# A change to a kernel

A Trainium2 kernel in raw Bass. Each change is traced through the code before it is run; then its result is given, and at the end why.

## The inputs

The reference program's inputs, by name, type and shape:

~~~text
x: float32 [128, 128, 128]
adj: float32 [128, 128, 128]
L0_gnn_W: float32 [128, 128]
L0_gnn_b: float32 [128]
L0_ffn_Wr: float32 [128, 8]
L0_ffn_br: float32 [8]
L0_ffn_ln_g: float32 [8, 128]
L0_ffn_ln_b: float32 [8, 128]
L0_ffn_W1: float32 [8, 128, 512]
L0_ffn_b1: float32 [8, 512]
L0_ffn_W2: float32 [8, 512, 128]
L0_ffn_b2: float32 [8, 128]
~~~

## The kernel

This version passes the check below. Parts that the changes do not touch are left out, as marked.

~~~python
# ... lines 1 to 8 stand in the diff
P = 128
EPS = 1e-5
TINY = 1.2e-38
WSCALE = 64.0
GPU = 4
# ... lines 14 to 21 stand in the diff
    if not isinstance(count, int) or count > 0:
        eng.wait_ge(sem, count)
class Time:
    def __init__(self, ring, i, k, active):
        self.ring, self.i, self.k, self.active = ring, i, k, active
    def unit(self, stage):
        m, r = self.i + (self.k - stage) // self.ring, (self.k - stage) % self.ring
        return self.ring * m + r, m, r
def steps(eng, ring, units, last_stage, step, start_round=None):
    def one(i, k, active):
        if k == 0 and start_round:
            start_round(i)
        step(Time(ring, i, k, active))
    def peeled(t):
        one(t // ring, t % ring, [0 <= t - s < units for s in range(last_stage + 1)])
    for t in range(2 * ring):
        peeled(t)
    with eng.Fori(2, units // ring) as i:
        for k in range(ring):
# ... lines 41 to 56 stand in the diff
    B, N, D = x.shape
    E, _, H = w1.shape
    HJ = H // P
    TOKENS = B * N
# ... lines 61 to 78 stand in the diff
    rows_u = rows[0:TOKENS, :].rearrange("(u c n) f -> u n c f", c=GPU, n=P)
    rows_c = rows[0:TOKENS, :].rearrange("(c n) f -> n c f", n=P)
    out_rows = out.rearrange("b n d -> (b n) d")
    with ExitStack() as ctx:
        def sb(name, shape, dt=F32, where=ctx):
# ... lines 84 to 90 stand in the diff
        iota_e = sb("iota_e", [P, B, E], BF16)
        ident_h = sb("ident_h", [P, P], F16)
# ... lines 93 to 96 left out
        gnn_w_in = sb("gnn_w_in", [P, P])
        gnn_v = sb("gnn_v", [P, P])
# ... lines 99 to 126 stand in the diff
            pair_rows = sb("pair_rows", [P, RING_A, GPU, 2 * D], where=a)
            adjT = sb("adjT", [P, 3, UW], where=a)
# ... lines 129 to 160 left out
        tiles_end = sb("tiles_end", [P, PAIRS])
# ... lines 162 to 166 left out
        based = onehot[:, :, :].rearrange("p q c -> p (q c)")[:, 0:ROUNDS * LISTS].rearrange(
            "p (n s) -> p n s", n=ROUNDS)
# ... lines 169 to 192 stand in the diff
        small_ld = sem("small_ld")
        w1_ld, w2_ld = ([sem(f"{n}_ld{half}") for half in range(2)] for n in ("w1", "w2"))
# ... lines 195 to 201 stand in the diff
         xnT_ok, lg_ps, lg_ok) = (sem("a_" + n) for n in (
# ... lines 203 to 224 stand in the diff
                eng.wait_ge(rows_st[r], 16 * ((UNITS - r + RING_A - 1) // RING_A))
        @block.sync
        def _(sp):
            def step(t):
# ... lines 229 to 252 left out
            sp.wait_ge(consts, CONSTS)
            sp.dma_start(rows[TOKENS:TOKENS + 1, :], zero_row[:, :]).then_inc(pad_st, 16)
            sp.wait_ge(wab_ok, 1)
            sp.dma_start(rows_c[:, :, 2 * D:2 * D + 2], wab[:, :, :]).then_inc(wab_st, 16)
            sp.wait_ge(pad_st, 16)
# ... lines 258 to 264 stand in the diff
            pool.memset(ident[:, :], 0.0).then_inc(ident_ok, 1)
# ... lines 266 to 271 stand in the diff
            pool.wait_ge(pool_ok, 2)
            def step(t):
# ... lines 274 to 290 left out
            def const(ins):
                ins.then_inc(consts, 1)
# ... lines 293 to 295 left out
            const(pool.affine_select(out=before[:, :], in_=before[:, :], compare_op=ALU.is_gt, fill=0.0,
                                     base=0, pattern=[[1, P]], channel_multiplier=-1))
            const(pool.memset(keep[:, :, 0], 0.0))
            const(pool.memset(ones_b[:, :], 1.0))
            for ap, pattern, base, per_row in ((iota_q, [[1, PAIRS], [0, B]], 0, 0),
# ... lines 301 to 319 stand in the diff
                made[0] += 1
                ins.then_inc(pool_link, 1)
                pool.wait_ge(pool_link, made[0])
            s = {n: t[:, :] for n, t in sm.items()}
            pool.wait_ge(share_ok, 1)
            then(pool.tensor_tensor(s["w2"], s["e"], s["w1"], ALU.mult))
            pool.tensor_tensor(s["t1"], s["first"], s["w1"], ALU.mult)
            then(pool.tensor_tensor(s["t2"], s["first"], s["w2"], ALU.mult))
# ... lines 328 to 330 left out
            pool.tensor_tensor(wab[:, :, 1], s["w1"], s["t2"], ALU.add).then_inc(wab_ok, 1)
            pool.wait_ge(list_ok, 1)
# ... lines 333 to 371 stand in the diff
                act.dma_start(dst, src).then_inc(loaded, 16)
            small(gnn_w_in[:, :], gnn_w, gnn_ld)
# ... lines 374 to 395 stand in the diff
                    ge(act, xs_ok, u + 1)
                    ge(act, agg_ps, u - 1)
                    for c in range(GPU):
                        last = act.activation(xd[:, r % 2, c], x_in[:, r, c], ACT.Identity,
                                              bias=nms[:, r % 2, c:c + 1], scale=xs[:, r % 2, c:c + 1])
# ... lines 401 to 414 left out
                if t.active[2]:
# ... lines 416 to 418 left out
                    act.activation(aggT[:, r % 2], bank[2][:, :], ACT.Copy).then_inc(agg_ok, 1)
                if t.active[STAT2 + 1]:
                    u, m, r = t.unit(STAT2 + 1)
# ... lines 422 to 428 stand in the diff
                if t.active[7]:
                    u, m, r = t.unit(7)
                    ge(act, xnT_ps, u + 1)
# ... lines 432 to 452 stand in the diff
                    if c % DVE_STEP != DVE_STEP - 1:
                        if c >= 8 or not isinstance(n, int):
                            act.wait_ge(acc_ps, WB * n + (c - 7))
                        act.activation(hi_step[:, c % 8], iota_hi[:, :], ACT.Sign,
                                       bias=sm["step_bias"][:, bass.ds(WB * n + c, 1)]).then_inc(step_ok, 1)
# ... lines 458 to 509 stand in the diff
                if t.active[0]:
                    u, m, r = t.unit(0)
# ... lines 512 to 543 left out
                if t.active[7]:
# ... lines 545 to 548 left out
                    for c in range(GPU):
                        last = pe.transpose(bank[6][:, c * P:(c + 1) * P], pair_rows[:, r, c, 0:D], ident[:, :])
                    last.then_inc(xnT_ps, 1)
# ... lines 552 to 562 stand in the diff
                      stop=True).then_inc(prefix_ps, 1)
            pe.wait_ge(rank_ok, 1)
# ... lines 565 to 567 left out
            with pe.Fori(0, ROUNDS // 2) as n2:
                for half in range(2):
                    n = 2 * n2 + half
                    pe.wait_ge(acc_used, n + 1)
                    for c in range(WB):
                        pe.wait_ge(hot_ok, WB * n + (c + 1))
                        if c % DVE_STEP != DVE_STEP - 1:
                            pe.wait_ge(step_ok, ACT_STEPS * n + (c - c // DVE_STEP + 1))
# ... lines 576 to 639 stand in the diff
            dve.tensor_reduce(gnn_u[:, 0:1], gnn_w_in[:, :], AX.X, ALU.add).then_inc(gnn_sum, 1)
            dve.wait_ge(gnn_sum, 1)
            dve.tensor_scalar(gnn_u[:, 1:2], gnn_b_col[:, :], gnn_u[:, 0:1], 1.0 / D, ALU.subtract,
                              ALU.mult).then_inc(gnn_sum, 1)
            def step(t):
# ... lines 645 to 700 left out
                if t.active[1]:
# ... lines 702 to 704 left out
                    dve.scalar_tensor_tensor(nms[:, r1 % 2], mr[:, r1 % 2], 1.0, dinv[:, r1], ALU.add,
                                             ALU.mult).then_inc(xs_ok, 1)
                if t.active[STAT2 + 1]:
                    ge(dve, rt_ok, u5 + 1)
                    dve.tensor_tensor(ratio[:, r5], rt[:, r5 % 2], y[:, par, 2 * GPU:3 * GPU],
# ... lines 710 to 716 stand in the diff
                if t.active[8]:
                    u8, _, r8 = t.unit(8)
# ... lines 719 to 725 left out
            def then(ins):
                made[0] += 1
                ins.then_inc(link, 1)
                dve.wait_ge(link, made[0])
# ... lines 730 to 752 left out
            then(dve.tensor_scalar(s["b"], s["b"], float(E - 1), None, ALU.add))
            then(dve.tensor_scalar(s["t3"], s["a"], -0.5, E - 1.5, ALU.mult, ALU.add))
# ... lines 755 to 765 stand in the diff
                                   q_h[:, :].unsqueeze(1).to_broadcast([P, PAIRS, B]), ALU.is_equal))
            flat = "p q c -> p (q c)"
# ... lines 768 to 784 left out
            then(dve.tensor_reduce(s["slot"], slots[:, :, :].rearrange("p q c -> p c q"), AX.X, ALU.add))
            dve.wait_ge(rank_ps, 1)
            then(dve.tensor_tensor(s["slot"], s["slot"], bank[5][:, 0:B], ALU.add))
            then(dve.tensor_copy(slot_i[:, :], s["slot"]))
# ... lines 789 to 814 left out
            hot(ROUNDS - 1)
            keep_sums(ROUNDS - 2, 0)
# ... lines 817 to 827 stand in the diff
                dve.tensor_scalar(tb[:, :], tb[:, :], 1.0, None, ALU.add).then_inc(tiles_ok, 1)
            for some in (slice(0, FIRST), slice(FIRST, LISTS)):
# ... lines 830 to 839 left out
                                       ALU.mult))
                dve.scalar_tensor_tensor(list_i[:, some], list_f[:, some], -1.0, list_t[:, some], ALU.add,
# ... lines 842 to 881 stand in the diff
    import concourse.bacc as bacc
# ... lines 883 to 893 left out
~~~

## The check

Each version is built for the chip and then run in the instruction-level simulator with its race detector on. The run must end, and the outputs must be finite and agree with the reference within bounds. A version can fail by a data race, a semaphore race, a deadlock, NaN or inf, wrong values, a read of memory that it has not written, or a refusal by the build. The simulator fills memory that was never written with NaN and refuses most reads of bytes that still belong to an earlier tile.

## Change 1, to the kernel above

~~~diff
--- before.py
+++ after.py
@@ -1,8 +1,9 @@
+import itertools
 from contextlib import ExitStack
 import concourse.bass as bass
 from concourse import mybir
 F32, F16, BF16 = mybir.dt.float32, mybir.dt.float16, mybir.dt.bfloat16
-I32, U32 = mybir.dt.int32, mybir.dt.uint32
+I32, U32, U8 = mybir.dt.int32, mybir.dt.uint32, mybir.dt.uint8
 ALU = mybir.AluOpType
 ACT = mybir.ActivationFunctionType
 AX = mybir.AxisListType
@@ -14,8 +15,10 @@
 DVE_STEP = 5
 ACT_XN = 2
 WB = 16
-RING_A, RING_B = 6, 6
-W1_STAGE, W2_STAGE = 3, 4
+RING_A, RING_B = 6, 8
+AHEAD = 6
+HINTS, HINT_EVERY = 6, 8
+WEIGHTS_AT = 0
 def ge(eng, sem, count, most=None):
     if isinstance(count, int) and most is not None:
         count = min(count, most)
@@ -41,16 +44,29 @@
             one(i, k, [True] * (last_stage + 1))
     for t in range(units // ring * ring, units + last_stage):
         peeled(t)
-class Offsets:
-    def __init__(self, eng, name, table, most):
-        self.eng, self.table, self.most = eng, table, most
-        self.regs = [eng.alloc_register(f"{name}_offset{n}") for n in range(2 * (RING_B + 1))]
-    def load(self, i):
-        at = self.table[:, :, :].rearrange("o t n -> o (t n)")
-        self.eng.load(self.regs, at[0:1, bass.ds(2 * RING_B * i, 2 * (RING_B + 1))])
-        self.values = [self.eng.snap(reg, min_val=0, max_val=self.most) for reg in self.regs]
-    def of(self, t, stage, n):
-        return self.values[2 * (t.k - stage + W2_STAGE) + n]
+class Weights:
+    def __init__(self, eng, table, tensor, stride, order):
+        self.eng, self.table, self.stride = eng, table, stride
+        self.bytes = tensor[:, :, :].rearrange("p e n -> p (e n)").bitcast(U8)
+        self.regs = [eng.alloc_register(f"expert{n}") for n in range(4)]
+        self.at, self.order, self.count = {}, order, 0
+    def load(self, u):
+        if u not in self.at:
+            flat = self.table[:, :, :].rearrange("o t n -> o (t n)")
+            self.eng.load(self.regs, flat[0:1, 2 * u:2 * u + 4])
+            for k, reg in enumerate(self.regs):
+                self.at.setdefault(u + k // 2, []).append(self.eng.snap(
+                    reg, min_val=0, max_val=7 * self.stride, guaranteed_mod_val=0, out_of_modulus=256))
+    def ahead(self):
+        for u, n, place in itertools.islice(self.order, HINTS):
+            self.load(u)
+            self.eng.to_reg(self.at[u][n] + (WEIGHTS_AT + 2 * place))
+    def of(self, u, n, place):
+        return self.bytes[:, bass.ds(self.at[u][n] + 2 * place, 2 * P)].bitcast(F16)
+    def used(self):
+        self.count += 1
+        if self.count % HINT_EVERY == 0:
+            self.ahead()
 def pick(ap, u):
     return ap[bass.ds(u, 1)].rearrange("o n c d -> (o n) c d")
 def gnn_moe(nc, x, adj, gnn_w, gnn_b, wr, br, ln_g, ln_b, w1, b1, w2, b2, out):
@@ -61,18 +77,17 @@
     UNITS = B // GPU
     UW = GPU * P
     PAIRS = E * (E - 1) // 2
-    SUBS = 2
-    TW = SUBS * P
-    TILES = (TOKENS + PAIRS * (TW - 1)) // TW
-    LISTS = TILES * SUBS
+    TW = P
+    LISTS = (TOKENS + PAIRS * (TW - 1)) // TW
     ROW = 2 * D + 2
     PAD_ROW = TOKENS
     ROUNDS = B // WB
-    FIRST = 2 * SUBS * RING_B
+    FIRST = 2 * RING_B
     ACT_STEPS = WB - WB // DVE_STEP
     LW = 104
-    BIAS = 2 * HJ
-    assert N == P and D == P and B == P and H % TW == 0
+    W1H, W1L, W2H, W2L, B2 = 0, H, 2 * H, 3 * H, 4 * H
+    WPE = 4 * H + D
+    assert N == P and D == P and B == P and H % TW == 0 and P < LISTS <= 2 * P
     rows = nc.dram_tensor("token_rows", [TOKENS + 1, ROW], F32).ap()
     x_u = x.rearrange("(u c) n d -> u n c d", c=GPU)
     adj_u = adj.rearrange("(u c) n m -> u n c m", c=GPU)
@@ -84,7 +99,12 @@
             return where.enter_context(nc.sbuf_tensor(name, shape, dt))
         def sem(name):
             return ctx.enter_context(nc.semaphore(name))
+        wts = sb("wts", [P, E, WPE], F16)
         ident = sb("ident", [P, P])
+        lean = sb("lean", [P, P])
+        mix = sb("mix", [P, E, P])
+        last_row = sb("last_row", [1, P])
+        ones_2 = sb("ones_2", [P, P], F16)
         before = sb("before", [P, P], BF16)
         ones_b = sb("ones_b", [P, P], BF16)
         neg_half = sb("neg_half", [P, 4 * GPU])
@@ -99,28 +119,26 @@
         gnn_b_col = sb("gnn_b_col", [P, 1])
         gnn_u = sb("gnn_u", [P, 2])
         gnn_v_in = sb("gnn_v_in", [P, P])
+        wr_in = sb("wr_in", [P, E])
         wr_sb = sb("wr_sb", [P, LW])
         br_all = sb("br_all", [P, E])
         ln_in = sb("ln_in", [2 * E, P])
         lnT = sb("lnT", [P, 2 * E])
-        b1_in = sb("b1_in", [E * HJ, P])
-        b2_in = sb("b2_in", [E, D])
-        biases = sb("biases", [P, E, BIAS])
+        b2_in = sb("b2_in", [64, E, D])
+        b2_h = sb("b2_h", [64, E, D], F16)
         w1_f = sb("w1_f", [P, E, H])
         w2_f = sb("w2_f", [P, E, H])
         w_s = sb("w_s", [P, E, H])
-        w1_s = sb("w1_s", [P, E, 2, H], F16)
-        w2_s = sb("w2_s", [P, E, 2, H], F16)
+        b1_in = w_s[0:1, :, :].rearrange("p e h -> p (e h)")
         gelu_first = sb("gelu_first", [1, 1])
         zero_row = sb("zero_row", [1, ROW])
         iota_q = sb("iota_q", [P, PAIRS, B], F16)
         keep = sb("keep", [P, PAIRS, B], F16)
-        iota_t = sb("iota_t", [P, 1])
+        iota_t = sb("iota_t", [P, 2])
         a_ends = sb("a_ends", [P, E - 1])
         logits = sb("logits", [P, B, E])
         list_i = sb("list_i", [P, LISTS], I32)
-        pe_at = sb("pe_at", [1, TILES + 3 * RING_B, 2], I32)
-        act_at = sb("act_at", [1, TILES + 3 * RING_B, 2], I32)
+        pe_at = sb("pe_at", [1, LISTS + 1, 2], I32)
         with ExitStack() as a:
             x_in = sb("x_in", [P, RING_A, GPU, P], where=a)
             adj_in = sb("adj_in", [P, RING_A, GPU, P], where=a)
@@ -169,24 +187,21 @@
         found = by_round[:, ROUNDS * (LISTS + 1):ROUNDS * (2 * LISTS + 1)].rearrange("p (n s) -> p n s", n=ROUNDS)
         list_f = sb("list_f", [P, LISTS])
         list_t = sb("list_t", [P, LISTS])
-        after = sb("after", [P, PAIRS])
-        q_of = sb("q_of", [P, 1])
-        ta = sb("ta", [P, 1])
-        tb = sb("tb", [P, 1])
+        after = sb("after", [P, 2, PAIRS])
+        q_of = sb("q_of", [P, 2])
+        ta = sb("ta", [P, 2])
+        tb = sb("tb", [P, 2])
         with ExitStack() as early:
             rank = sb("rank", [P, PAIRS, B], F16, where=early)
-        tile_row = sb("tile_row", [P, RING_B, SUBS, ROW])
-        get_idx = sb("get_idx", [P, RING_B, SUBS], I32)
-        put_idx = sb("put_idx", [P, RING_B, SUBS], I32)
-        xh = sb("xh", [P, 2, TW], F16)
-        xl = sb("xl", [P, 2, TW], F16)
-        hid = sb("hid", [P, 2, HJ, TW])
-        hid_h = sb("hid_h", [P, 2, 2, HJ, TW], F16)
-        hid_l = sb("hid_l", [P, 2, 2, HJ, TW], F16)
-        yT = sb("yT", [P, 2, 2, TW])
-        part = sb("part", [P, 2, SUBS, D])
-        result = sb("result", [P, RING_B, SUBS, D])
-        bank = [ctx.enter_context(nc.psum_tensor(f"bank{n}", [P, 512], F32)) for n in range(8)]
+        tile_row = sb("tile_row", [P, RING_B, ROW])
+        xh = sb("xh", [P, 3, P], F16)
+        xl = sb("xl", [P, 3, P], F16)
+        hid_h = sb("hid_h", [P, 3, 2, HJ, P], F16)
+        hid_l = sb("hid_l", [P, 3, 2, HJ, P], F16)
+        part = sb("part", [P, 2, D])
+        result = sb("result", [P, RING_B, D])
+        banks = ctx.enter_context(nc.psum_tensor("banks", [P, 8, 512], F32))
+        bank = [banks[:, n, :] for n in range(8)]
         x_ld = [sem(f"x_ld{r}") for r in range(RING_A)]
         adj_ld = [sem(f"adj_ld{r}") for r in range(RING_A)]
         rows_st = [sem(f"rows_st{r}") for r in range(RING_A)]
@@ -195,7 +210,7 @@
         pad_st, wab_st = sem("pad_st"), sem("wab_st")
         filled, consts = sem("filled"), sem("consts")
         wr_zero, gnn_ld, gnn_sum = sem("wr_zero"), sem("gnn_ld"), sem("gnn_sum")
-        ident_ok, pool_ok = sem("ident_ok"), sem("pool_ok")
+        ident_ok, pool_ok, lean_ok = sem("ident_ok"), sem("pool_ok"), sem("lean_ok")
         prep_ps, prep_ok = sem("prep_ps"), sem("prep_ok")
         (stats_ok, mv_ok, ve_ok, z_ok, y_ok, dinv_ok, xs_ok, xd_ok, adjT_ps, adjT_ok, agg_ps,
          agg_ok, gnn_ps, relu_ok, x1_ok, nm2_ok, xn_ok, xn_act_ok, rt_ok, ratio_ok, xnT_ps,
@@ -203,22 +218,22 @@
              "stats", "mv", "ve", "z", "y", "dinv", "xs", "xd", "adjT_ps", "adjT", "agg_ps", "agg",
              "gnn_ps", "relu", "x1", "nm2", "xn", "xn_act", "rt", "ratio", "xnT_ps", "xnT",
              "lg_ps", "lg"))
-        link, pool_link, gap_ok, exp_ok, share_ok, wab_ok, count_ok, prefix_ps, tiles_ok, tiles_ps, bias_ok, rank_ok, rank_ps = (
+        link, pool_link, gap_ok, exp_ok, share_ok, wab_ok, count_ok, prefix_ps, tiles_ok, tiles_ps, rank_ok, rank_ps = (
             sem("r_" + n) for n in ("link", "pool_link", "gap", "exp", "share", "wab", "count", "prefix_ps",
-                                    "tiles", "tiles_ps", "bias", "rank", "rank_ps"))
-        slot_ok, hot_ok, step_ok, acc_ps, acc_used, list_ok, table_ok, shift_ps = (sem("r_" + n) for n in (
-            "slot", "hot", "step", "acc_ps", "acc_used", "list", "table", "shift_ps"))
+                                    "tiles", "tiles_ps", "rank", "rank_ps"))
+        slot_ok, hot_ok, step_ok, acc_ps, acc_used, list_ok, table_ok = (sem("r_" + n) for n in (
+            "slot", "hot", "step", "acc_ps", "acc_used", "list", "table"))
         scaled_ok, high_ok, low_ok = sem("w_scaled"), sem("w_high"), sem("w_low")
+        mix_ps, mix_ok, b2_ok = sem("w_mix_ps"), sem("w_mix"), sem("w_b2")
         row_ld = [sem(f"row_ld{r}") for r in range(RING_B)]
         out_st = [sem(f"out_st{r}") for r in range(RING_B)]
-        (get_idx_ok, put_idx_ok, xT_ps, xh_ok, xl_ok, z_ps, hid_ok, hh_ok, hl_ok, y_ps, yT_ok, back_ps,
-         part_ok, res_ok) = (sem("b_" + n) for n in (
-             "get_idx", "put_idx", "xT_ps", "xh", "xl", "z_ps", "hid", "hh", "hl", "y_ps", "yT",
-             "back_ps", "part", "res"))
+        (xT_ps, xh_ok, xl_ok, z_ps, hh_ok, hid_ok, hl_ok, y_ps, part_ok, res_ok) = (sem("b_" + n) for n in (
+            "xT_ps", "xh", "xl", "z_ps", "hh", "hid", "hl", "y_ps", "part", "res"))
         STAT2 = 5
         STEPS_A = UNITS + STAT2
-        SMALL = 6
-        CONSTS = 13
+        SMALL = 7
+        LEAN = 9
+        CONSTS = 12
         block = ctx.enter_context(nc.Block())
         def rows_left(eng):
             for r in range(RING_A):
@@ -258,7 +273,7 @@
             sp.wait_ge(wab_st, 16)
             rows_left(sp)
             for r in range(RING_B):
-                sp.wait_ge(out_st[r], 16 * SUBS * ((TILES - r + RING_B - 1) // RING_B))
+                sp.wait_ge(out_st[r], 16 * ((LISTS - r + RING_B - 1) // RING_B))
         @block.gpsimd
         def _(pool):
             pool.memset(wr_sb[:, :], 0.0).then_inc(wr_zero, 1)
@@ -266,6 +281,20 @@
             pool.wait_ge(ident_ok, 1)
             pool.affine_select(out=ident[:, :], in_=ident[:, :], compare_op=ALU.not_equal, fill=1.0, base=0,
                                pattern=[[-1, P]], channel_multiplier=1).then_inc(ident_ok, 1)
+            pool.wait_ge(ident_ok, 2)
+            pool.affine_select(out=lean[:, :], in_=ident[:, :], compare_op=ALU.not_equal, fill=-1.0, base=1 - P,
+                               pattern=[[0, P]], channel_multiplier=1).then_inc(lean_ok, 1)
+            pool.memset(last_row[:, :], 0.0).then_inc(lean_ok, 1)
+            pool.memset(ones_2[:, :], 0.0).then_inc(lean_ok, 1)
+            pool.memset(wts[:, :, B2:WPE], 0.0).then_inc(lean_ok, 1)
+            pool.wait_ge(lean_ok, 4)
+            pool.memset(lean[:, P - 1:P], 0.0).then_inc(lean_ok, 1)
+            pool.memset(last_row[:, P - 1:P], WSCALE).then_inc(lean_ok, 1)
+            pool.memset(ones_2[0:1, :], 1.0).then_inc(lean_ok, 1)
+            pool.wait_ge(lean_ok, 7)
+            pool.memset(ones_2[32:33, :], 1.0).then_inc(lean_ok, 1)
+            pool.wait_ge(lean_ok, 8)
+            pool.memset(pair_rows[:, :, :, D - 1:D], 1.0).then_inc(lean_ok, 1)
             pool.memset(neg_half[:, :], -0.5).then_inc(pool_ok, 1)
             pool.iota(iota_e[...], pattern=[[0, B], [1, E]], base=-E, channel_multiplier=0,
                       allow_small_or_imprecise_dtypes=True).then_inc(pool_ok, 1)
@@ -301,19 +330,19 @@
                                                (iota_lo, [[1, P]], 0, 0), (iota_hi, [[1, LISTS + 1]], -1, 0),
                                                (number, [[P, WB]], 1, 1),
                                                (round_base, [[WB * P, ROUNDS]], 0, 0),
-                                               (iota_t, [[1, 1]], 0, 1)):
+                                               (iota_t, [[P, 2]], 0, 1)):
                 const(pool.iota(ap[...], pattern=pattern, base=base, channel_multiplier=per_row,
                                 allow_small_or_imprecise_dtypes=True))
             const(pool.memset(zero_row[:, :], 0.0))
             const(pool.memset(pe_at[:, :, :], 0))
-            const(pool.memset(act_at[:, :, :], 0))
             for a in range(E - 1):
                 end = sum(E - 1 - n for n in range(a + 1))
                 last = pool.memset(a_ends[:, a:a + 1], float(end))
             const(last)
-            for n, split in enumerate((w1_s, w2_s)):
-                pool.wait_ge(high_ok, n + 1)
-                pool.tensor_tensor(split[:, :, 1, :], w_s[:, :, :], split[:, :, 0, :],
+            for n, (high, low) in enumerate(((W1H, W1L), (W2H, W2L))):
+                ge(pool, scaled_ok, E)
+                ge(pool, high_ok, n)
+                pool.tensor_tensor(wts[:, :, low:low + H], w_s[:, :, :], wts[:, :, high:high + H],
                                    ALU.subtract).then_inc(low_ok, 1)
             made = [0]
             def then(ins):
@@ -333,39 +362,28 @@
             pool.wait_ge(wab_st, 16)
             pool.wait_ge(pad_st, 16)
             rows_left(pool)
-            last_row, last_token = pool.to_reg(TOKENS), pool.to_reg(TOKENS - 1)
-            def step_b(t):
-                if t.active[1]:
-                    u1, _, r1 = t.unit(1)
-                    ge(pool, get_idx_ok, u1 + 1)
-                    ge(pool, res_ok, u1 - RING_B + 1)
-                if t.active[0]:
-                    u, m, r = t.unit(0)
-                    ge(pool, row_ld[r], 16 * SUBS * m)
-                    pool.tensor_copy(get_idx[:, r, :], list_i[:, bass.ds(SUBS * u, SUBS)]).then_inc(get_idx_ok, 1)
-                if t.active[1]:
-                    for sub in range(SUBS):
-                        pool.indirect_dma_start(
-                            tile_row[:, r1, sub, :], None, rows[:, :],
-                            bass.IndirectOffsetOnAxis(ap=get_idx[:, r1, sub:sub + 1].bitcast(U32), axis=0),
-                            bounds_check=last_row, oob_is_err=False).then_inc(row_ld[r1], 16)
-                pool.wait_ge(list_ok, 1 if isinstance(t.i, int) and (t.i, t.k) < (1, RING_B - 1) else 2)
-                if t.active[6]:
-                    u6, _, r6 = t.unit(6)
-                    ge(pool, res_ok, u6 + 1)
-                    ge(pool, put_idx_ok, u6 + 1)
-                if t.active[5]:
-                    u, m, r = t.unit(5)
-                    ge(pool, out_st[r], 16 * SUBS * m)
-                    pool.tensor_copy(put_idx[:, r, :], list_i[:, bass.ds(SUBS * u, SUBS)]).then_inc(put_idx_ok, 1)
-                if t.active[6]:
-                    for sub in range(SUBS):
-                        pool.indirect_dma_start(
-                            out_rows,
-                            bass.IndirectOffsetOnAxis(ap=put_idx[:, r6, sub:sub + 1].bitcast(U32), axis=0),
-                            result[:, r6, sub, :], None,
-                            bounds_check=last_token, oob_is_err=False).then_inc(out_st[r6], 16)
-            steps(pool, RING_B, TILES, 6, step_b)
+            last_row_at, last_token = pool.to_reg(TOKENS), pool.to_reg(TOKENS - 1)
+            def gather(u):
+                r, m = u % RING_B, u // RING_B
+                ge(pool, res_ok, u - RING_B + 1)
+                pool.indirect_dma_start(
+                    tile_row[:, r, :], None, rows[:, :],
+                    bass.IndirectOffsetOnAxis(ap=list_i[:, u:u + 1].bitcast(U32), axis=0),
+                    bounds_check=last_row_at, oob_is_err=False).then_inc(row_ld[r], 16)
+            def scatter(u):
+                r, m = u % RING_B, u // RING_B
+                pool.wait_ge(res_ok, u + 1)
+                pool.indirect_dma_start(
+                    out_rows, bass.IndirectOffsetOnAxis(ap=list_i[:, u:u + 1].bitcast(U32), axis=0),
+                    result[:, r, :], None,
+                    bounds_check=last_token, oob_is_err=False).then_inc(out_st[r], 16)
+            for u in range(AHEAD):
+                gather(u)
+            pool.wait_ge(list_ok, 2)
+            for u in range(LISTS):
+                if u + AHEAD < LISTS:
+                    gather(u + AHEAD)
+                scatter(u)
         @block.scalar
         def _(act):
             def small(dst, src, loaded):
@@ -374,22 +392,30 @@
             small(gnn_b_col[:, :], gnn_b.rearrange("(d a) -> d a", a=1), gnn_ld)
             small(ln_in[0:E, :], ln_g, small_ld)
             small(ln_in[E:2 * E, :], ln_b, small_ld)
-            small(b1_in[:, :], b1.rearrange("e (j p) -> (e j) p", p=P), small_ld)
-            small(b2_in[:, :], b2, small_ld)
+            small(b1_in, b1.rearrange("(o e) h -> o (e h)", o=1), small_ld)
+            small(b2_in[0:1], b2.rearrange("(o e) d -> o e d", o=1), small_ld)
+            small(b2_in[32:33], b2.rearrange("(o e) d -> o e d", o=1), small_ld)
             small(br_all[:, :], br.partition_broadcast(P), small_ld)
-            act.wait_ge(wr_zero, 1)
-            small(wr_sb[:, 0:E], wr, small_ld)
+            small(wr_in[:, :], wr, small_ld)
             act.wait_ge(gnn_sum, 2)
             act.activation(gnn_v_in[:, :], gnn_w_in[:, :], ACT.Identity, bias=gnn_u[:, 1:2]).then_inc(gnn_sum, 1)
             act.wait_ge(ident_ok, 2)
             act.activation(ident_h[:, :], ident[:, :], ACT.Copy)
             act.wait_ge(prep_ps, 1)
             act.activation(gnn_v[:, :], bank[7][:, 0:P], ACT.Copy)
-            act.activation(lnT[:, 0:E], bank[7][:, P:P + E], ACT.Copy, scale=WSCALE)
-            act.activation(lnT[:, E:2 * E], bank[7][:, P + E:P + 2 * E], ACT.Copy)
-            act.activation(biases[:, :, 0:HJ], bank[7][:, 2 * P:2 * P + E * HJ].rearrange(
-                "p (e j) -> p e j", j=HJ), ACT.Copy)
-            act.activation(biases[:, :, HJ], bank[7][:, 3 * P:3 * P + E], ACT.Copy).then_inc(prep_ok, 1)
+            act.activation(lnT[:, :], bank[7][:, P:P + 2 * E], ACT.Copy, scale=WSCALE).then_inc(mix_ok, 1)
+            act.wait_ge(wr_zero, 1)
+            act.activation(wr_sb[:, 0:E], bank[7][:, P + 2 * E:P + 3 * E], ACT.Copy).then_inc(prep_ok, 1)
+            act.wait_ge(mix_ok, 1)
+            for e in range(E):
+                last = act.activation(mix[:, e, :], lean[:, :], ACT.Copy, scale=lnT[:, e:e + 1])
+            last.then_inc(mix_ok, 1)
+            act.wait_ge(mix_ok, 2)
+            act.activation(mix[:, :, P - 1], lnT[:, E:2 * E], ACT.Copy).then_inc(mix_ok, 1)
+            act.wait_ge(small_ld, 16 * SMALL)
+            act.wait_ge(lean_ok, LEAN)
+            act.activation(b2_h[32:33], b2_in[32:33], ACT.Copy, scale=WSCALE)
+            act.activation(wts[0:1, :, B2:WPE], b2_in[0:1], ACT.Copy, scale=WSCALE).then_inc(b2_ok, 1)
             def step(t):
                 if t.active[2]:
                     u, m, r = t.unit(2)
@@ -422,7 +448,7 @@
                     par = (r + STAT2) % 2
                     ge(act, nm2_ok, u + 1)
                     for c in range(GPU - ACT_XN, GPU):
-                        last = act.activation(pair_rows[:, r, c, 0:D], pair_rows[:, r, c, D:2 * D], ACT.Identity,
+                        last = act.activation(pair_rows[:, r, c, 0:D - 1], pair_rows[:, r, c, D:2 * D - 1], ACT.Identity,
                                               bias=nm2[:, r % 2, c:c + 1],
                                               scale=y[:, par, 3 * GPU + c:3 * GPU + c + 1])
                     last.then_inc(xn_act_ok, 1)
@@ -432,21 +458,19 @@
                     ge(act, lg_ps, u - 1)
                     act.activation(xnT[:, r % 2], bank[6][:, :], ACT.Copy).then_inc(xnT_ok, 1)
             steps(act, RING_A, UNITS, 7, step)
-            for half in w1_ld:
-                act.wait_ge(half, 16)
             for e in range(E):
-                last = act.activation(w_s[:, e, :], w1_f[:, e, :], ACT.Copy, scale=lnT[:, e:e + 1])
-            last.then_inc(scaled_ok, 1)
-            act.wait_ge(scaled_ok, 1)
-            act.activation(w1_s[:, :, 0, :], w_s[:, :, :], ACT.Copy).then_inc(high_ok, 1)
+                act.wait_ge(mix_ps, e + 1)
+                act.activation(w_s[:, e, :], bank[6 + e % 2], ACT.Copy)
+                last = act.activation(wts[:, e, W1H:W1H + H], bank[6 + e % 2], ACT.Copy)
+                last.then_inc(scaled_ok, 1)
             act.wait_ge(gap_ok, 1)
             act.activation(sm["e"][:, :], sm["t1"][:, :], ACT.Exp).then_inc(exp_ok, 1)
             act.wait_ge(low_ok, 1)
             for half in w2_ld:
                 act.wait_ge(half, 16)
             act.activation(w_s[:, :, :], w2_f[:, :, :], ACT.Copy, scale=WSCALE).then_inc(scaled_ok, 1)
-            act.wait_ge(scaled_ok, 2)
-            act.activation(w2_s[:, :, 0, :], w_s[:, :, :], ACT.Copy).then_inc(high_ok, 1)
+            act.wait_ge(scaled_ok, E + 1)
+            act.activation(wts[:, :, W2H:W2H + H], w_s[:, :, :], ACT.Copy).then_inc(high_ok, 1)
             act.wait_ge(slot_ok, 1)
             def steps_of_round(n):
                 for c in range(WB):
@@ -458,52 +482,35 @@
             steps_of_round(0)
             with act.Fori(1, ROUNDS) as n:
                 steps_of_round(n)
-            act.wait_ge(bias_ok, 1)
-            act.activation(gelu_first[:, :], biases[0:1, 0, 0:1], ACT.Gelu)
+            act.activation(gelu_first[:, :], neg_half[0:1, 0:1], ACT.Gelu)
             act.wait_ge(tiles_ps, 1)
             act.wait_ge(consts, CONSTS)
             for n in range(2):
-                for at, size in ((pe_at, 2 * H), (act_at, BIAS)):
-                    last = act.activation(at[:, W2_STAGE:W2_STAGE + TILES, n], bank[0][0:1, n * P:n * P + TILES],
-                                          ACT.Copy, scale=float(size))
+                last = act.activation(pe_at[:, 0:LISTS, n], bank[0][0:1, 2 * n * P:2 * n * P + LISTS],
+                                      ACT.Copy, scale=float(2 * WPE))
             last.then_inc(table_ok, 1)
-            act.wait_ge(table_ok, 1)
-            bias_of = biases[:, :, :].rearrange("p e n -> p (e n)")
-            act_offset = Offsets(act, "act", act_at, BIAS * (E - 1))
-            def expert(t, n):
-                if t.active[3]:
-                    u, m, r = t.unit(3)
-                    e = act_offset.of(t, W1_STAGE, n)
-                    ge(act, hl_ok, 2 * u + n - 1)
-                    for j in range(HJ):
-                        if j % 2 == 0:
-                            ge(act, z_ps, 4 * u + (2 * n + j // 2 + 1))
-                        last = act.activation(hid[:, n, j], bank[2 * n + j // 2][:, j % 2 * TW:(j % 2 + 1) * TW],
-                                              ACT.Gelu, bias=bias_of[:, bass.ds(e + j, 1)], scale=1.0 / WSCALE)
-                    last.then_inc(hid_ok, 1)
-                if t.active[4]:
-                    u, m, r = t.unit(4)
-                    e = act_offset.of(t, W2_STAGE, n)
-                    ge(act, y_ps, 2 * u + n + 1)
-                    ge(act, back_ps, u - 1)
-                    act.activation(yT[:, r % 2, n], bank[5 + n][:, 0:TW], ACT.Identity,
-                                   bias=bias_of[:, bass.ds(e + HJ, 1)], scale=1.0 / WSCALE).then_inc(yT_ok, 1)
-            def step_b(t):
-                expert(t, 0)
-                if t.active[2]:
-                    u, m, r = t.unit(2)
-                    ge(act, xT_ps, u + 1)
-                    ge(act, z_ps, 4 * u - 4)
-                    act.activation(xh[:, r % 2], bank[4][:, 0:TW], ACT.Copy).then_inc(xh_ok, 1)
-                expert(t, 1)
-            steps(act, RING_B, TILES, 4, step_b, start_round=act_offset.load)
+            def high_x(u):
+                act.wait_ge(xT_ps, u + 1)
+                ge(act, z_ps, u - 2)
+                act.activation(xh[:, u % 3], bank[4 + u % 2][:, 0:P], ACT.Copy).then_inc(xh_ok, 1)
+            high_x(0)
+            high_x(1)
+            for u in range(LISTS):
+                z = banks[:, 2 * (u % 2):2 * (u % 2) + 2, :].rearrange("p n (j t) -> p n j t", t=P)
+                act.wait_ge(z_ps, u + 1)
+                ge(act, y_ps, u - 2)
+                act.activation(hid_h[:, u % 3], z, ACT.Gelu, scale=1.0 / WSCALE).then_inc(hh_ok, 1)
+                act.wait_ge(hh_ok, u + 1)
+                act.activation(z, z, ACT.Gelu, scale=1.0 / WSCALE).then_inc(hid_ok, 1)
+                if u + 2 < LISTS:
+                    high_x(u + 2)
         @block.tensor
         def _(pe):
             pe.wait_ge(small_ld, 16 * SMALL)
             pe.wait_ge(ident_ok, 2)
             pe.transpose(bank[7][:, P:P + 2 * E], ln_in[:, :], ident[0:2 * E, 0:2 * E])
-            pe.transpose(bank[7][:, 2 * P:2 * P + E * HJ], b1_in[:, :], ident[0:E * HJ, 0:E * HJ])
-            pe.transpose(bank[7][:, 3 * P:3 * P + E], b2_in[:, :], ident[0:E, 0:E])
+            pe.wait_ge(lean_ok, LEAN)
+            pe.matmul(bank[7][:, P + 2 * E:P + 3 * E], lean[:, :], wr_in[:, :], start=True, stop=True)
             pe.wait_ge(gnn_sum, 3)
             pe.transpose(bank[7][:, 0:P], gnn_v_in[:, :], ident[:, :]).then_inc(prep_ps, 1)
             def step(t):
@@ -552,11 +559,13 @@
             steps(pe, RING_A, UNITS, 8, step)
             for half in w1_ld:
                 pe.wait_ge(half, 16)
-            for n in range(E * HJ):
-                e, j = divmod(n, HJ)
-                last = pe.matmul(bank[0][:, n:n + 1], w1_f[:, e, j * P:(j + 1) * P], lnT[:, E + e:E + e + 1],
-                                 start=True, stop=True)
-            last.then_inc(shift_ps, 1)
+            pe.wait_ge(mix_ok, 3)
+            pe.wait_ge(lg_ok, UNITS)
+            for e in range(E):
+                ge(pe, scaled_ok, e - 1)
+                pe.matmul(bank[6 + e % 2], mix[:, e, :], w1_f[:, e, :], start=True, stop=False)
+                pe.matmul(bank[6 + e % 2], last_row[:, :], b1_in[:, e * H:(e + 1) * H], start=False,
+                          stop=True).then_inc(mix_ps, 1)
             pe.wait_ge(count_ok, 1)
             pe.matmul(bank[1][:, 0:PAIRS], before[:, :], row_count[:, :], start=True, stop=True)
             pe.matmul(bank[2][:, 0:PAIRS], ones_b[:, :], row_count[:, :], start=True,
@@ -576,64 +585,68 @@
                         pe.matmul(bank[3 + half][:, 0:LISTS + 1], lo_hot[:, c % 8], hi_step[:, c % 8],
                                   start=(c == 0), stop=(c == WB - 1)).then_inc(acc_ps, 1)
             pe.wait_ge(tiles_ok, 2)
-            pe.matmul(bank[0][0:1, 0:P], ta[:, :], ident[:, :], start=True, stop=True)
-            pe.matmul(bank[0][0:1, P:2 * P], tb[:, :], ident[:, :], start=True, stop=True).then_inc(tiles_ps, 1)
+            for n, t in enumerate((ta, tb)):
+                for col in range(2):
+                    last = pe.matmul(bank[0][0:1, (2 * n + col) * P:(2 * n + col + 1) * P], t[:, col:col + 1],
+                                     ident[:, :], start=True, stop=True)
+            last.then_inc(tiles_ps, 1)
             pe.wait_ge(low_ok, 2)
+            pe.wait_ge(b2_ok, 2)
             pe.wait_ge(table_ok, 1)
-            w1_at = w1_s[:, :, :, :].rearrange("p e l h -> p (e l h)")
-            w2_at = w2_s[:, :, :, :].rearrange("p e l h -> p (e l h)")
-            pe_offset = Offsets(pe, "pe", pe_at, 2 * H * (E - 1))
-            def expert(t, n):
-                if t.active[3]:
-                    u, m, r = t.unit(3)
-                    at = pe_offset.of(t, W1_STAGE, n)
-                    ge(pe, xh_ok, u + 1)
-                    ge(pe, xl_ok, u + 1)
-                    ge(pe, hid_ok, 2 * u + n - 1)
-                    for j in range(HJ):
-                        o = bank[2 * n + j // 2][:, j % 2 * TW:(j % 2 + 1) * TW]
-                        high = w1_at[:, bass.ds(at + j * P, P)]
-                        pe.matmul(o, high, xh[:, r % 2], start=True, stop=False)
-                        pe.matmul(o, high, xl[:, r % 2], start=False, stop=False)
-                        last = pe.matmul(o, w1_at[:, bass.ds(at + (H + j * P), P)], xh[:, r % 2],
-                                         start=False, stop=True)
-                        if j % 2 == 1:
-                            last.then_inc(z_ps, 1)
-                if t.active[4]:
-                    u, m, r = t.unit(4)
-                    at = pe_offset.of(t, W2_STAGE, n)
-                    ge(pe, yT_ok, 2 * u + n - 1)
-                    ge(pe, hl_ok, 2 * u + n + 1)
-                    o = bank[5 + n][:, 0:TW]
-                    for j in range(HJ):
-                        high = w2_at[:, bass.ds(at + j * P, P)]
-                        pe.matmul(o, high, hid_h[:, r % 2, n, j], start=(j == 0), stop=False)
-                        pe.matmul(o, high, hid_l[:, r % 2, n, j], start=False, stop=False)
-                        last = pe.matmul(o, w2_at[:, bass.ds(at + (H + j * P), P)], hid_h[:, r % 2, n, j],
-                                         start=False, stop=(j == HJ - 1))
+            def places():
+                for u in range(LISTS + 2):
+                    if u < LISTS:
+                        for n in range(2):
+                            for j in range(HJ):
+                                yield u, n, W1H + j * P
+                                yield u, n, W1L + j * P
+                    if u >= 2:
+                        for n in range(2):
+                            yield u - 2, n, B2
+                            for j in range(HJ):
+                                yield u - 2, n, W2H + j * P
+                                yield u - 2, n, W2L + j * P
+            weights = Weights(pe, pe_at, wts, 2 * WPE, places())
+            def mm(out, stationary, moving, start, stop):
+                last = pe.matmul(out, stationary, moving, start=start, stop=stop)
+                weights.used()
+                return last
+            def turn(u):
+                pe.wait_ge(row_ld[u % RING_B], 16 * (u // RING_B + 1))
+                ge(pe, xl_ok, u - 1)
+                pe.transpose(bank[4 + u % 2][:, 0:P], tile_row[:, u % RING_B, 0:D], ident[:, :]).then_inc(xT_ps, 1)
+            for _ in range(4):
+                weights.ahead()
+            turn(0)
+            turn(1)
+            for u in range(LISTS + 2):
+                if u < LISTS:
+                    weights.load(u)
+                    pe.wait_ge(xl_ok, u + 1)
+                    ge(pe, hl_ok, u - 1)
+                    for n in range(2):
+                        for j in range(HJ):
+                            o = banks[:, 2 * (u % 2) + n, j * P:(j + 1) * P]
+                            high = weights.of(u, n, W1H + j * P)
+                            mm(o, high, xh[:, u % 3], True, False)
+                            mm(o, high, xl[:, u % 3], False, False)
+                            last = mm(o, weights.of(u, n, W1L + j * P), xh[:, u % 3], False, True)
+                    last.then_inc(z_ps, 1)
+                if u + 2 < LISTS:
+                    turn(u + 2)
+                if u >= 2:
+                    v = u - 2
+                    pe.wait_ge(hl_ok, v + 1)
+                    ge(pe, res_ok, v - 1)
+                    for n in range(2):
+                        o = bank[6 + v % 2][:, n * D:(n + 1) * D]
+                        mm(o, ones_2[:, :], weights.of(v, n, B2), True, False)
+                        for j in range(HJ):
+                            high = weights.of(v, n, W2H + j * P)
+                            mm(o, hid_h[:, v % 3, n, j], high, False, False)
+                            mm(o, hid_h[:, v % 3, n, j], weights.of(v, n, W2L + j * P), False, False)
+                            last = mm(o, hid_l[:, v % 3, n, j], high, False, j == HJ - 1)
                     last.then_inc(y_ps, 1)
-            def step_b(t):
-                expert(t, 0)
-                if t.active[5]:
-                    u, m, r = t.unit(5)
-                    ge(pe, yT_ok, 2 * u + 2)
-                    ge(pe, res_ok, u)
-                    for sub in range(SUBS):
-                        for n in range(2):
-                            last = pe.transpose(bank[7][:, (SUBS * sub + n) * D:(SUBS * sub + n + 1) * D],
-                                                yT[:, r % 2, n, sub * P:(sub + 1) * P], ident[:, :])
-                    last.then_inc(back_ps, 1)
-                if t.active[2]:
-                    u, m, r = t.unit(2)
-                    ge(pe, row_ld[r], 16 * SUBS * (m + 1))
-                    ge(pe, xh_ok, u)
-                    ge(pe, xl_ok, u)
-                    for sub in range(SUBS):
-                        last = pe.transpose(bank[4][:, sub * P:(sub + 1) * P], tile_row[:, r, sub, 0:D],
-                                            ident[:, :])
-                    last.then_inc(xT_ps, 1)
-                expert(t, 1)
-            steps(pe, RING_B, TILES, 5, step_b, start_round=pe_offset.load)
         @block.vector
         def _(dve):
             dve.wait_ge(gnn_ld, 32)
@@ -710,7 +723,7 @@
                                       ALU.mult).then_inc(ratio_ok, 1)
                 if t.active[STAT2 + 1]:
                     for c in range(GPU - ACT_XN):
-                        last = dve.tensor_scalar(pair_rows[:, r5, c, 0:D], pair_rows[:, r5, c, D:2 * D],
+                        last = dve.tensor_scalar(pair_rows[:, r5, c, 0:D - 1], pair_rows[:, r5, c, D:2 * D - 1],
                                                  mv2[:, r5 % 2, c, 0:1], y[:, par, 3 * GPU + c:3 * GPU + c + 1],
                                                  ALU.subtract, ALU.mult)
                     last.then_inc(xn_ok, 1)
@@ -755,11 +768,11 @@
             then(dve.tensor_tensor(s["t3"], s["t3"], s["a"], ALU.mult))
             then(dve.tensor_tensor(q_h[:, :], s["t3"], s["b"], ALU.add))
             dve.wait_ge(exp_ok, 1)
-            then(dve.tensor_scalar(s["t2"], s["e"], 1.0, None, ALU.add))
+            then(dve.tensor_scalar(s["t2"], s["e"], WSCALE, WSCALE, ALU.mult, ALU.add))
             dve.reciprocal(s["w1"], s["t2"]).then_inc(share_ok, 1)
-            dve.wait_ge(shift_ps, 1)
-            dve.tensor_tensor(biases[:, :, 0:HJ], biases[:, :, 0:HJ],
-                              bank[0][:, 0:E * HJ].rearrange("p (e j) -> p e j", j=HJ), ALU.add).then_inc(bias_ok, 1)
+            dve.wait_ge(b2_ok, 1)
+            dve.scalar_tensor_tensor(wts[32:33, :, B2:WPE], b2_in[32:33], WSCALE, b2_h[32:33], ALU.mult,
+                                     ALU.subtract).then_inc(b2_ok, 1)
             rows_left(dve)
             dve.wait_ge(consts, CONSTS)
             then(dve.tensor_tensor(onehot[:, :, :], iota_q[:, :, :],
@@ -817,11 +830,13 @@
             keep_sums(ROUNDS - 1, 1)
             dve.wait_ge(acc_used, 2 + ROUNDS)
             def tiles_experts():
-                then(dve.tensor_scalar(after[:, :], tiles_end[:, :], iota_t[:, :], None, ALU.is_le))
-                then(dve.tensor_reduce(q_of[:, :], after[:, :], AX.X, ALU.add))
+                then(dve.tensor_tensor(after[:, :, :], tiles_end[:, :].unsqueeze(1).to_broadcast([P, 2, PAIRS]),
+                                       iota_t[:, :].unsqueeze(2).to_broadcast([P, 2, PAIRS]), ALU.is_le))
+                then(dve.tensor_reduce(q_of[:, :], after[:, :, :], AX.X, ALU.add))
                 then(dve.tensor_scalar(q_of[:, :], q_of[:, :], float(PAIRS - 1), None, ALU.min))
-                then(dve.tensor_scalar(after[:, 0:E - 1], a_ends[:, :], q_of[:, :], None, ALU.is_le))
-                then(dve.tensor_reduce(ta[:, :], after[:, 0:E - 1], AX.X, ALU.add))
+                then(dve.tensor_tensor(after[:, :, 0:E - 1], a_ends[:, :].unsqueeze(1).to_broadcast([P, 2, E - 1]),
+                                       q_of[:, :].unsqueeze(2).to_broadcast([P, 2, E - 1]), ALU.is_le))
+                then(dve.tensor_reduce(ta[:, :], after[:, :, 0:E - 1], AX.X, ALU.add))
                 then(dve.tensor_scalar(tb[:, :], ta[:, :], 0.5, -(E - 1.5), ALU.mult, ALU.add))
                 then(dve.tensor_tensor(tb[:, :], tb[:, :], ta[:, :], ALU.mult))
                 then(dve.tensor_tensor(tb[:, :], tb[:, :], q_of[:, :], ALU.add))
@@ -842,40 +857,34 @@
                                          ALU.add).then_inc(list_ok, 1)
                 if some.start == 0:
                     tiles_experts()
-            def split(t, n):
-                if t.active[3]:
-                    u, m, r = t.unit(3)
-                    ge(dve, y_ps, 2 * u + n - 3)
-                    ge(dve, hid_ok, 2 * u + n + 1)
-                    dve.tensor_copy(hid_h[:, r % 2, n], hid[:, n]).then_inc(hh_ok, 1)
-                    ge(dve, hh_ok, 2 * u + n + 1)
-                    dve.tensor_tensor(hid_l[:, r % 2, n], hid[:, n], hid_h[:, r % 2, n],
-                                      ALU.subtract).then_inc(hl_ok, 1)
-            def step_b(t):
-                split(t, 0)
-                if t.active[2]:
-                    u, m, r = t.unit(2)
-                    ge(dve, xh_ok, u + 1)
-                    ge(dve, z_ps, 4 * u - 4)
-                    dve.tensor_tensor(xl[:, r % 2], bank[4][:, 0:TW], xh[:, r % 2], ALU.subtract).then_inc(xl_ok, 1)
-                if t.active[5]:
-                    u, m, r = t.unit(5)
-                    ge(dve, back_ps, u + 1)
-                    for sub in range(SUBS):
-                        o = bank[7][:, SUBS * sub * D:(SUBS * sub + 1) * D]
-                        last = dve.scalar_tensor_tensor(part[:, r % 2, sub], o, tile_row[:, r, sub, 2 * D:2 * D + 1],
-                                                        tile_row[:, r, sub, D:2 * D], ALU.mult, ALU.add)
-                    last.then_inc(part_ok, 1)
-                    ge(dve, part_ok, u + 1)
-                    ge(dve, out_st[r], 16 * SUBS * m)
-                    for sub in range(SUBS):
-                        o = bank[7][:, (SUBS * sub + 1) * D:(SUBS * sub + 2) * D]
-                        last = dve.scalar_tensor_tensor(result[:, r, sub], o,
-                                                        tile_row[:, r, sub, 2 * D + 1:2 * D + 2],
-                                                        part[:, r % 2, sub], ALU.mult, ALU.add)
-                    last.then_inc(res_ok, 1)
-                split(t, 1)
-            steps(dve, RING_B, TILES, 5, step_b)
+            def low_x(u):
+                dve.wait_ge(xh_ok, u + 1)
+                ge(dve, z_ps, u - 2)
+                dve.tensor_tensor(xl[:, u % 3], bank[4 + u % 2][:, 0:P], xh[:, u % 3],
+                                  ALU.subtract).then_inc(xl_ok, 1)
+            def combine(u):
+                r, m = u % RING_B, u // RING_B
+                y_n = [bank[6 + u % 2][:, n * D:(n + 1) * D] for n in range(2)]
+                dve.wait_ge(y_ps, u + 1)
+                dve.scalar_tensor_tensor(part[:, u % 2], y_n[0], tile_row[:, r, 2 * D:2 * D + 1],
+                                         tile_row[:, r, D:2 * D], ALU.mult, ALU.add).then_inc(part_ok, 1)
+                dve.wait_ge(part_ok, u + 1)
+                ge(dve, out_st[r], 16 * m)
+                dve.scalar_tensor_tensor(result[:, r], y_n[1], tile_row[:, r, 2 * D + 1:2 * D + 2],
+                                         part[:, u % 2], ALU.mult, ALU.add).then_inc(res_ok, 1)
+            low_x(0)
+            low_x(1)
+            for u in range(LISTS):
+                z_u = banks[:, 2 * (u % 2):2 * (u % 2) + 2, :].rearrange("p n (j t) -> p n j t", t=P)
+                dve.wait_ge(hid_ok, u + 1)
+                ge(dve, y_ps, u - 2)
+                dve.tensor_tensor(hid_l[:, u % 3], z_u, hid_h[:, u % 3], ALU.subtract).then_inc(hl_ok, 1)
+                if u + 2 < LISTS:
+                    low_x(u + 2)
+                if u >= 2:
+                    combine(u - 2)
+            combine(LISTS - 2)
+            combine(LISTS - 1)
 def kernel(x, adj, L0_gnn_W, L0_gnn_b, L0_ffn_Wr, L0_ffn_br, L0_ffn_ln_g, L0_ffn_ln_b, L0_ffn_W1,
            L0_ffn_b1, L0_ffn_W2, L0_ffn_b2):
     import numpy as np
~~~

### Trace

1. Diff in order. `Offsets` becomes `Weights` (byte offsets, four registers, early `to_reg`). Tiles shrink to TW = 128. `wts` replaces `w1_s`/`w2_s`; `lean`, `mix`, `last_row`, `ones_2`, `b2_h` are new; `b1_in` aliases `w_s[0:1]`. `banks` is one PSUM tensor. Pool gains nine `lean_ok` increments; list loops unroll. ACT builds `mix`, `b2` and applies Gelu twice. PE folds gain and bias into W1. DVE widens `tiles_experts`, and `combine` reads PSUM.

2. Sizes. `max_val=7 * self.stride` and `z` as `(j t)` with t=128 against `hid_h` give E=8, H=512, HJ=4. TOKENS=16384, PAIRS=28, LISTS=(16384+28·127)//128=155, so `P < LISTS <= 2 * P` holds. WPE=2176, stride 4352 bytes = 17·256, so `out_of_modulus=256` is true. Largest byte slice: 30464+4096+256=34816, the end of `wts` exactly.

3. Space. `wts` is 34816 B against 32768 before; `mix`, `b2_in`, `b2_h` and small tiles bring early growth to roughly 12 KB, while the late buffers lose about 24 KB (`hid` 8192, `yT` 4096, and so on). Several phase-A tiles are left out, so no total can be formed.

4. `lean_ok`: four increments, wait 4; three more, wait 7; one, wait 8; the `pair_rows` memset makes 9 = LEAN. The `ones_2` rows 0 and 32 each follow the zero fill. `SMALL`: ln_g, ln_b, b1, b2 twice, br, wr = 7. `CONSTS` drops one for `act_at`: 12.

5. Does the algebra keep the values? `lean` column m<127 gives w[m]−w[127] and column 127 gives 0. The normalised row sums to zero, so replacing its last entry by 1 loses nothing for the router. For W1, `mix` scales rows by 64·g and its column 127 is 64·ln_b; `last_row` adds 64·b1 to output row 127. The constant 1 in column D−1 picks that row up. Gelu uses `scale=1.0 / WSCALE`, and 64 in W2 and b2 is undone by `WSCALE, WSCALE, ALU.mult, ALU.add` before the reciprocal. Values agree.

6. Is the constant column written before it is read? Its memset carries the ninth `lean_ok`, and PE and ACT both wait for LEAN before their steps. The writes now stop at `0:D - 1`, so the printed phase-A code keeps it in all six slots.

7. `wr_sb` was covered by `small_ld`; now ACT writes it with `prep_ok`. PE needs that write complete before the router matmul. `gnn_v` is covered by the same increment, and its reader is in the lines left out, so the wait is unseen. No fault follows from printed lines.

8. Alias of `b1_in`. Matmul e reads slice e, increments `mix_ps`; ACT waits `e + 1` before `w_s[:, e, :]`, so each slice is read before being replaced. Banks: e=2 waits `scaled_ok` 1, bank 6 emptied. Bank 6/7 before that: `pe.wait_ge(lg_ok, UNITS)`. Pool's low half of W1 waits `scaled_ok` 8; ACT reuses `w_s` after `low_ok` 1; Pool's second pass waits `high_ok` 1, which is now incremented only by W2.

9. b2: ACT writes row 0 and `b2_h`, increment 1; DVE waits 1, writes row 32, increment 2; PE waits 2. All DVE operands start at partition 32. The other rows of that region and of `ones_2` were zeroed, so K=128 reads no unwritten bytes.

10. Tables. `iota_t` is p+128·col. Four matmuls fill columns 0–511 of bank 0; ACT takes 0:155 and 256:411. Each is its own complete group, so a later start clears bits, not data, as the Trainium skill says of `first_mm`. Loads happen at even u; u=154 reads 308:312 of 312 entries, the last two zero from the memset. `gelu_first` loses `bias_ok` and reads `neg_half`, made before phase A.

11. PSUM in the tile loop. z(u) uses banks 0,1 or 2,3. mm1(2) waits `hl_ok` 1, after DVE read z(0). ACT writes in place after `hh_ok`; DVE waits `hid_ok`, so no two engines share a bank there. The Trainium skill allows ACT and DVE 4-byte PSUM writes. turn(2) waits `xl_ok` 1 for bank 4. mm2(2) waits `res_ok` 1 for bank 6. Before the loop, `tiles_ok` 2, `low_ok` 2 and `table_ok` cover banks 0–7.

12. Three-slot buffers. xh(3) waits `z_ps` 1, xl(3) the same. hid_h(3) and hid_l(3) wait `y_ps` 1. `hl_ok` also implies ACT's `hid_h`. These close.

13. Deadlock? PE trip u: mm1(u), turn(u+2), mm2(u−2). mm1(u) needs low_x(u), done in DVE trip u−2; mm2(u−2) needs hl(u−2). ACT gelu(u) needs y(u−3), PE trip u−1. DVE trip u ends on combine(u−2), which needs mm2(u−2), and PE reaches it after `xl_ok` u+1, already given. Last: PE trips 155, 156 feed combine(153), combine(154). Pool: before scatter(u) gathers reach u+6, while res(u) needs rows only to u+4. No cycle.

14. Rings of eight. gather(8) waits `res_ok` 1, so DVE has finished slot 0; result(8) waits `out_st[0]` 16. The final sync counts 16·ceil((155−r)/8), matching 155 scatters. The first six gathers lie within FIRST=16 under `list_ok` 1; later ones wait 2. `list_i` is not rewritten, so the removed index copies need no replacement. `tile_row` over `rank` is ordered by `list_ok`.

15. Registers. Each tile has 50 `mm` calls, hence about 37.5 early values against 34 places, so `ahead` drifts by 3.5 per tile, some 500 places by the end. Could this exhaust registers? `snap` keeps values across the reload of `regs`, so they are not stale; whether the builder holds or drops early `to_reg` results is not printed. It is a build risk, not a shown fault.

16. Weighing: every followed buffer and count closes. The riskiest new access is in-place Gelu on z shared by PE, ACT and DVE; `dve.wait_ge(hid_ok, u + 1)` and `ge(pe, hl_ok, u - 1)` close it. The likely remaining failure would be a build refusal over registers or dynamic bitcasts. The forecast is a pass.

Verdict before the run: it passes the check (chance of passing: 73 in 100).

### Result

The version passed the check.

## Why change 1 passed

A near version failed with a data race:

~~~text
RaceCondition: Serialization hazard (Pool instruction with Q7 core 2 writing SBUF partitions 32-47 then Pool instruction with Q7 core 0 writing SBUF partitions 32-47): the earlier instruction is Pool instruction #13 and engine Pool is only synchronized with Pool instructions through #12 when the current instruction issues; two Q7 cores both reading, or both writing, the same 16 SBUF partitions at the same time can corrupt data and hang the Pool engine (seen on trn2 hardware). Make the Pool engine wait for the earlier instruction's completion before it issues the current one.
Earlier instruction:
[cut]
~~~

From that version to this one:

~~~diff
--- before.py
+++ after.py
@@ -292,5 +292,7 @@
             pool.memset(last_row[:, P - 1:P], WSCALE).then_inc(lean_ok, 1)
             pool.memset(ones_2[0:1, :], 1.0).then_inc(lean_ok, 1)
+            pool.wait_ge(lean_ok, 7)
             pool.memset(ones_2[32:33, :], 1.0).then_inc(lean_ok, 1)
+            pool.wait_ge(lean_ok, 8)
             pool.memset(pair_rows[:, :, :, D - 1:D], 1.0).then_inc(lean_ok, 1)
             pool.memset(neg_half[:, :], -0.5).then_inc(pool_ok, 1)
~~~

The weak place is the run of Pool memsets after `pool.wait_ge(lean_ok, 4)`. `pool.memset(lean[:, P - 1:P], 0.0)` covers 128 partitions from start 0, so core 2 writes partitions 32-47. `pool.memset(ones_2[32:33, :], 1.0)` starts at partition 32, so core 0 writes there. The tiles differ, but the hazard goes by partitions, not bytes.

The Trainium skill's GPSIMD page says that consecutive Pool instructions are no barrier between the Q7 cores. The rule that two cores must not write the same 16 partitions at once comes from the message.

In the near version nothing waits between these memsets. Its message names core 2 and then core 0 writing partitions 32-47. The listing is cut, but after the wait for 4 the `lean` column is the only full-height Pool write before `ones_2[32:33, :]`, which is the only printed Pool write that starts at partition 32, so these two are the pair.

The passing version adds `pool.wait_ge(lean_ok, 7)`. Seven increments precede the row-32 memset, so the `lean` column is complete. `pool.wait_ge(lean_ok, 8)` orders the mirrored case: core 0 on partition 32, then core 2 within the full-height `pair_rows` memset. A version with only the first wait was not run.

The trace in hindsight. The forecast was right. Step 4 came closest to deciding it: it recounted `lean_ok` 4, 7, 8 and 9 correctly, but gave only the order after the zero fill as its use. That order already follows from the wait for 4, so it does not explain the waits for 7 and 8, and the overlap of Q7 cores was never asked about. Step 16 therefore put the riskiest new access elsewhere, at the in-place Gelu, and the likely remaining failure at a build refusal. Step 7 rests on a left-out reader, step 3 on a total not formed, and step 15 on builder behaviour. The pass settles for this build and simulator that space and registers suffice and that no race was found around `prep_ok`; it settles nothing about the chip.

To carry over. When a change adds back-to-back Pool compute instructions whose operands start at different partitions, map each one's Q7 cores from its own start partition, and check for a completion wait wherever two different cores write the same 16 partitions, even in different tiles.
